# First raw-Bass version of the whole DLRM tower: embedding gather, three CIN layers over tiles in a five-engine software pipeline, and the top MLP

A Trainium2 kernel in raw Bass, reviewed for correctness before it was run.

## The reference

~~~python
import numpy as np
import jax
import jax.numpy as jnp
def _softmax(x, axis=-1):
    return jax.nn.softmax(x, axis=axis)
def _gelu(x):
    return jax.nn.gelu(x, approximate=True)
def _silu(x):
    return jax.nn.silu(x)
def _sigmoid(x):
    return jax.nn.sigmoid(x)
def _layernorm(x, axis=-1, eps=1e-05):
    m = jnp.mean(x, axis=axis, keepdims=True)
    v = jnp.var(x, axis=axis, keepdims=True)
    return (x - m) / jnp.sqrt(v + eps)
def _scatter_add(tgt, idx, src, axis=0):
    return tgt.at[idx].add(src)
def _segment_sum(src, seg, n):
    return jax.ops.segment_sum(src, seg, n)
kernel_name = 'mk_dlrm_tower_d1_rec_r8_0808de'
def setup_inputs(seed: int=0):
    np.random.seed(seed)
    _w = jnp.asarray
    def _rec_inputs():
        import jax
        import jax.numpy as jnp
        _tk = jax.random.key(seed)
        dense_ctx = jax.random.normal(jax.random.fold_in(_tk, 190), (1024, 16), jnp.float32)
        ids = jnp.stack([jax.random.randint(jax.random.fold_in(_tk, 200 + f), (1024,), 0, v, jnp.int32) for f, v in enumerate([1000, 1250, 1250, 125000, 12500, 1000, 125000, 1250, 125000, 1000, 12500, 12500, 125000, 1000, 125000, 1250, 12500, 1000, 1250, 1000, 1250, 1000, 125000, 125000, 1250, 12500, 1250, 1000, 1250, 1000, 1000, 125000, 1000, 125000, 1250, 125000, 12500, 125000, 1000])], axis=1)
        tbl_0 = 0.05 * jax.random.normal(jax.random.fold_in(_tk, 500 + 0), (1000, 16), jnp.float32)
        tbl_1 = 0.05 * jax.random.normal(jax.random.fold_in(_tk, 500 + 1), (1250, 16), jnp.float32)
        tbl_2 = 0.05 * jax.random.normal(jax.random.fold_in(_tk, 500 + 2), (1250, 16), jnp.float32)
        tbl_3 = 0.05 * jax.random.normal(jax.random.fold_in(_tk, 500 + 3), (125000, 16), jnp.float32)
        tbl_4 = 0.05 * jax.random.normal(jax.random.fold_in(_tk, 500 + 4), (12500, 16), jnp.float32)
        tbl_5 = 0.05 * jax.random.normal(jax.random.fold_in(_tk, 500 + 5), (1000, 16), jnp.float32)
        tbl_6 = 0.05 * jax.random.normal(jax.random.fold_in(_tk, 500 + 6), (125000, 16), jnp.float32)
        tbl_7 = 0.05 * jax.random.normal(jax.random.fold_in(_tk, 500 + 7), (1250, 16), jnp.float32)
        tbl_8 = 0.05 * jax.random.normal(jax.random.fold_in(_tk, 500 + 8), (125000, 16), jnp.float32)
        tbl_9 = 0.05 * jax.random.normal(jax.random.fold_in(_tk, 500 + 9), (1000, 16), jnp.float32)
        tbl_10 = 0.05 * jax.random.normal(jax.random.fold_in(_tk, 500 + 10), (12500, 16), jnp.float32)
        tbl_11 = 0.05 * jax.random.normal(jax.random.fold_in(_tk, 500 + 11), (12500, 16), jnp.float32)
        tbl_12 = 0.05 * jax.random.normal(jax.random.fold_in(_tk, 500 + 12), (125000, 16), jnp.float32)
        tbl_13 = 0.05 * jax.random.normal(jax.random.fold_in(_tk, 500 + 13), (1000, 16), jnp.float32)
        tbl_14 = 0.05 * jax.random.normal(jax.random.fold_in(_tk, 500 + 14), (125000, 16), jnp.float32)
        tbl_15 = 0.05 * jax.random.normal(jax.random.fold_in(_tk, 500 + 15), (1250, 16), jnp.float32)
        tbl_16 = 0.05 * jax.random.normal(jax.random.fold_in(_tk, 500 + 16), (12500, 16), jnp.float32)
        tbl_17 = 0.05 * jax.random.normal(jax.random.fold_in(_tk, 500 + 17), (1000, 16), jnp.float32)
        tbl_18 = 0.05 * jax.random.normal(jax.random.fold_in(_tk, 500 + 18), (1250, 16), jnp.float32)
        tbl_19 = 0.05 * jax.random.normal(jax.random.fold_in(_tk, 500 + 19), (1000, 16), jnp.float32)
        tbl_20 = 0.05 * jax.random.normal(jax.random.fold_in(_tk, 500 + 20), (1250, 16), jnp.float32)
        tbl_21 = 0.05 * jax.random.normal(jax.random.fold_in(_tk, 500 + 21), (1000, 16), jnp.float32)
        tbl_22 = 0.05 * jax.random.normal(jax.random.fold_in(_tk, 500 + 22), (125000, 16), jnp.float32)
        tbl_23 = 0.05 * jax.random.normal(jax.random.fold_in(_tk, 500 + 23), (125000, 16), jnp.float32)
        tbl_24 = 0.05 * jax.random.normal(jax.random.fold_in(_tk, 500 + 24), (1250, 16), jnp.float32)
        tbl_25 = 0.05 * jax.random.normal(jax.random.fold_in(_tk, 500 + 25), (12500, 16), jnp.float32)
        tbl_26 = 0.05 * jax.random.normal(jax.random.fold_in(_tk, 500 + 26), (1250, 16), jnp.float32)
        tbl_27 = 0.05 * jax.random.normal(jax.random.fold_in(_tk, 500 + 27), (1000, 16), jnp.float32)
        tbl_28 = 0.05 * jax.random.normal(jax.random.fold_in(_tk, 500 + 28), (1250, 16), jnp.float32)
        tbl_29 = 0.05 * jax.random.normal(jax.random.fold_in(_tk, 500 + 29), (1000, 16), jnp.float32)
        tbl_30 = 0.05 * jax.random.normal(jax.random.fold_in(_tk, 500 + 30), (1000, 16), jnp.float32)
        tbl_31 = 0.05 * jax.random.normal(jax.random.fold_in(_tk, 500 + 31), (125000, 16), jnp.float32)
        tbl_32 = 0.05 * jax.random.normal(jax.random.fold_in(_tk, 500 + 32), (1000, 16), jnp.float32)
        tbl_33 = 0.05 * jax.random.normal(jax.random.fold_in(_tk, 500 + 33), (125000, 16), jnp.float32)
        tbl_34 = 0.05 * jax.random.normal(jax.random.fold_in(_tk, 500 + 34), (1250, 16), jnp.float32)
        tbl_35 = 0.05 * jax.random.normal(jax.random.fold_in(_tk, 500 + 35), (125000, 16), jnp.float32)
        tbl_36 = 0.05 * jax.random.normal(jax.random.fold_in(_tk, 500 + 36), (12500, 16), jnp.float32)
        tbl_37 = 0.05 * jax.random.normal(jax.random.fold_in(_tk, 500 + 37), (125000, 16), jnp.float32)
        tbl_38 = 0.05 * jax.random.normal(jax.random.fold_in(_tk, 500 + 38), (1000, 16), jnp.float32)
        _rk = jax.random.fold_in(_tk, 7)
        W_top1 = 0.0606339 * jax.random.normal(jax.random.fold_in(_tk, 801), (272, 512), jnp.float32)
        W_top2 = 0.0441942 * jax.random.normal(jax.random.fold_in(_tk, 802), (512, 256), jnp.float32)
        W_top3 = 0.0625 * jax.random.normal(jax.random.fold_in(_tk, 803), (256, 1), jnp.float32)
        b_top1 = jnp.zeros((512,), jnp.float32)
        b_top2 = jnp.zeros((256,), jnp.float32)
        return (dense_ctx, ids, tbl_0, tbl_1, tbl_2, tbl_3, tbl_4, tbl_5, tbl_6, tbl_7, tbl_8, tbl_9, tbl_10, tbl_11, tbl_12, tbl_13, tbl_14, tbl_15, tbl_16, tbl_17, tbl_18, tbl_19, tbl_20, tbl_21, tbl_22, tbl_23, tbl_24, tbl_25, tbl_26, tbl_27, tbl_28, tbl_29, tbl_30, tbl_31, tbl_32, tbl_33, tbl_34, tbl_35, tbl_36, tbl_37, tbl_38, W_top1, b_top1, W_top2, b_top2, W_top3)
    dense_ctx, ids, tbl_0, tbl_1, tbl_2, tbl_3, tbl_4, tbl_5, tbl_6, tbl_7, tbl_8, tbl_9, tbl_10, tbl_11, tbl_12, tbl_13, tbl_14, tbl_15, tbl_16, tbl_17, tbl_18, tbl_19, tbl_20, tbl_21, tbl_22, tbl_23, tbl_24, tbl_25, tbl_26, tbl_27, tbl_28, tbl_29, tbl_30, tbl_31, tbl_32, tbl_33, tbl_34, tbl_35, tbl_36, tbl_37, tbl_38, W_top1, b_top1, W_top2, b_top2, W_top3 = _rec_inputs()
    def _L0_rec_setup():
        import jax, jax.numpy as jnp
        import numpy as np
        B, F0, D = (256, 39, 16)
        LAYER_SIZES = [128, 128, 128]
        key = jax.random.key(seed)
        ks = jax.random.split(key, 1 + 2 * len(LAYER_SIZES))
        inputs = jax.random.normal(ks[0], (B, F0, D), dtype=jnp.float32)
        out = {'inputs': inputs}
        field_nums = [F0]
        for i, size in enumerate(LAYER_SIZES):
            fk = field_nums[-1]
            fan_in = F0 * fk
            scale = np.sqrt(2.0 / (fan_in + size)).astype(np.float32)
            out[f'w{i}'] = jax.random.normal(ks[1 + 2 * i], (F0, fk, size), dtype=jnp.float32) * scale
            out[f'b{i}'] = jnp.zeros((size,), dtype=jnp.float32)
            field_nums.append(size // 2)
        return out
    _L0_rec_all = _L0_rec_setup()
    _L0_rec_in = {k: v for k, v in _L0_rec_all.items() if k in ('w0', 'w1', 'w2', 'b0', 'b1', 'b2')}
    del _L0_rec_all
    return {'dense_ctx': dense_ctx, 'ids': ids, 'tbl_0': tbl_0, 'tbl_1': tbl_1, 'tbl_2': tbl_2, 'tbl_3': tbl_3, 'tbl_4': tbl_4, 'tbl_5': tbl_5, 'tbl_6': tbl_6, 'tbl_7': tbl_7, 'tbl_8': tbl_8, 'tbl_9': tbl_9, 'tbl_10': tbl_10, 'tbl_11': tbl_11, 'tbl_12': tbl_12, 'tbl_13': tbl_13, 'tbl_14': tbl_14, 'tbl_15': tbl_15, 'tbl_16': tbl_16, 'tbl_17': tbl_17, 'tbl_18': tbl_18, 'tbl_19': tbl_19, 'tbl_20': tbl_20, 'tbl_21': tbl_21, 'tbl_22': tbl_22, 'tbl_23': tbl_23, 'tbl_24': tbl_24, 'tbl_25': tbl_25, 'tbl_26': tbl_26, 'tbl_27': tbl_27, 'tbl_28': tbl_28, 'tbl_29': tbl_29, 'tbl_30': tbl_30, 'tbl_31': tbl_31, 'tbl_32': tbl_32, 'tbl_33': tbl_33, 'tbl_34': tbl_34, 'tbl_35': tbl_35, 'tbl_36': tbl_36, 'tbl_37': tbl_37, 'tbl_38': tbl_38, 'W_top1': W_top1, 'b_top1': b_top1, 'W_top2': W_top2, 'b_top2': b_top2, 'W_top3': W_top3, 'L0_rec_w0': _L0_rec_in['w0'], 'L0_rec_w1': _L0_rec_in['w1'], 'L0_rec_w2': _L0_rec_in['w2'], 'L0_rec_b0': _L0_rec_in['b0'], 'L0_rec_b1': _L0_rec_in['b1'], 'L0_rec_b2': _L0_rec_in['b2']}
def reference(dense_ctx, ids, tbl_0, tbl_1, tbl_2, tbl_3, tbl_4, tbl_5, tbl_6, tbl_7, tbl_8, tbl_9, tbl_10, tbl_11, tbl_12, tbl_13, tbl_14, tbl_15, tbl_16, tbl_17, tbl_18, tbl_19, tbl_20, tbl_21, tbl_22, tbl_23, tbl_24, tbl_25, tbl_26, tbl_27, tbl_28, tbl_29, tbl_30, tbl_31, tbl_32, tbl_33, tbl_34, tbl_35, tbl_36, tbl_37, tbl_38, W_top1, b_top1, W_top2, b_top2, W_top3, L0_rec_w0, L0_rec_w1, L0_rec_w2, L0_rec_b0, L0_rec_b1, L0_rec_b2):
    import jax
    import jax.numpy as jnp
    def _L0_rec_ref(inputs, w0, w1, w2, b0, b1, b2):
        import jax, jax.numpy as jnp
        import numpy as np
        B, F0, D = (256, 39, 16)
        LAYER_SIZES = [128, 128, 128]
        x0 = inputs
        xk = inputs
        params = [(w0, b0), (w1, b1), (w2, b2)]
        n_layers = len(params)
        direct = []
        for idx, (W, b) in enumerate(params):
            z = jnp.einsum('bhd,bkd,hks->bsd', x0, xk, W) + b[None, :, None]
            z = jax.nn.relu(z)
            if idx != n_layers - 1:
                half = z.shape[1] // 2
                xk = z[:, :half, :]
                direct.append(z[:, half:, :])
            else:
                direct.append(z)
        logit = jnp.sum(jnp.concatenate(direct, axis=1), axis=-1)
        return logit
    e = jnp.stack([tbl_0[ids[:, 0]], tbl_1[ids[:, 1]], tbl_2[ids[:, 2]], tbl_3[ids[:, 3]], tbl_4[ids[:, 4]], tbl_5[ids[:, 5]], tbl_6[ids[:, 6]], tbl_7[ids[:, 7]], tbl_8[ids[:, 8]], tbl_9[ids[:, 9]], tbl_10[ids[:, 10]], tbl_11[ids[:, 11]], tbl_12[ids[:, 12]], tbl_13[ids[:, 13]], tbl_14[ids[:, 14]], tbl_15[ids[:, 15]], tbl_16[ids[:, 16]], tbl_17[ids[:, 17]], tbl_18[ids[:, 18]], tbl_19[ids[:, 19]], tbl_20[ids[:, 20]], tbl_21[ids[:, 21]], tbl_22[ids[:, 22]], tbl_23[ids[:, 23]], tbl_24[ids[:, 24]], tbl_25[ids[:, 25]], tbl_26[ids[:, 26]], tbl_27[ids[:, 27]], tbl_28[ids[:, 28]], tbl_29[ids[:, 29]], tbl_30[ids[:, 30]], tbl_31[ids[:, 31]], tbl_32[ids[:, 32]], tbl_33[ids[:, 33]], tbl_34[ids[:, 34]], tbl_35[ids[:, 35]], tbl_36[ids[:, 36]], tbl_37[ids[:, 37]], tbl_38[ids[:, 38]]], axis=1)
    z = _L0_rec_ref(e, L0_rec_w0, L0_rec_w1, L0_rec_w2, L0_rec_b0, L0_rec_b1, L0_rec_b2)
    z = z.reshape(z.shape[0], -1)
    h = jnp.concatenate([z, dense_ctx], axis=1)
    h = jnp.maximum(h @ W_top1 + b_top1, 0.0)
    h = jnp.maximum(h @ W_top2 + b_top2, 0.0)
    y = h @ W_top3
    return y
_drawn_inputs = setup_inputs
def setup_inputs(seed=0):
    import zlib
    import numpy as np
    out = dict(_drawn_inputs(seed))
    spreads = {'b_top1': (0.0, 2.0),
     'b_top2': (0.0, 2.0),
     'L0_rec_b0': (0.0, 0.339),
     'L0_rec_b1': (0.0, 0.532),
     'L0_rec_b2': (0.0, 0.8)}
    factors = {'tbl_0': 8.0,
     'tbl_1': 8.0,
     'tbl_2': 8.0,
     'tbl_3': 8.0,
     'tbl_4': 8.0,
     'tbl_5': 8.0,
     'tbl_6': 8.0,
     'tbl_7': 8.0,
     'tbl_8': 8.0,
     'tbl_9': 8.0,
     'tbl_10': 8.0,
     'tbl_11': 8.0,
     'tbl_12': 8.0,
     'tbl_13': 8.0,
     'tbl_14': 8.0,
     'tbl_15': 8.0,
     'tbl_16': 8.0,
     'tbl_17': 8.0,
     'tbl_18': 8.0,
     'tbl_19': 8.0,
     'tbl_20': 8.0,
     'tbl_21': 8.0,
     'tbl_22': 8.0,
     'tbl_23': 8.0,
     'tbl_24': 8.0,
     'tbl_25': 8.0,
     'tbl_26': 8.0,
     'tbl_27': 8.0,
     'tbl_28': 8.0,
     'tbl_29': 8.0,
     'tbl_30': 8.0,
     'tbl_31': 8.0,
     'tbl_32': 8.0,
     'tbl_33': 8.0,
     'tbl_34': 8.0,
     'tbl_35': 8.0,
     'tbl_36': 8.0,
     'tbl_37': 8.0,
     'tbl_38': 8.0,
     'L0_rec_w0': 8.0,
     'L0_rec_w1': 6.195,
     'L0_rec_w2': 4.8,
     'dense_ctx': 8.0}
    for name, (base, spread) in spreads.items():
        noise = np.random.default_rng([zlib.crc32(name.encode()), seed]).standard_normal(out[name].shape)
        drawn = base * np.exp(spread * noise) if base else spread * noise
        out[name] = jnp.asarray(drawn.astype(out[name].dtype))
    for name, factor in factors.items():
        out[name] = (out[name] * factor).astype(out[name].dtype)
    return out
~~~

## The kernel

A first version; none has passed the check yet.

The kernel gathers 39 embeddings per sample and transposes them into tiles of 512 columns (4 dims by 128 samples). It runs three compressed-interaction layers as VectorE outer products feeding TensorE matmuls. Layer 0 uses symmetry: `w0[h,k]` and `w0[k,h]` are summed so that only 20 cyclic shifts are needed, three per chunk. The engines run a hand-synchronised pipeline in which step t does layers 1 and 2 of tile t, layer 0 of tile t+1 and the transposes of tile t+2, with a runtime loop for the steady part. The direct halves are reduced over the embedding dims, and a three-matmul MLP produces `y`.

~~~python
from contextlib import ExitStack
import concourse.bass as bass
from concourse import mybir
F32 = mybir.dt.float32
I32 = mybir.dt.int32
ALU = mybir.AluOpType
ACT = mybir.ActivationFunctionType
AX_X = mybir.AxisListType.X
P = 128
FIELDS = 39
DIM = 16
SHIFTS = FIELDS // 2 + 1
SPC = P // FIELDS
ROWS0 = SPC * FIELDS
CHUNKS0 = -(-SHIFTS // SPC)
XROWS = FIELDS + CHUNKS0 * SPC - 1
UNITS = 128
HALF = UNITS // 2
CHUNKS = (FIELDS + 1) // 2
N = 512
DPT = N // P
TPB = DIM // DPT
PAIRS = CHUNKS // 2
PAIRS0 = -(-CHUNKS0 // 2)
PER_STEP = 2 * PAIRS + PAIRS0
SLOTS = 6
LOADS = 5
CPL = CHUNKS // LOADS
AHEAD = 2
class Tile:
    def __init__(self, first, turn=None):
        self.first, self.turn = first, turn
    def plus(self, n):
        return Tile(self.first + n, self.turn)
    def count(self, each, offset=0):
        fixed = each * self.first + offset
        return fixed if self.turn is None else self.turn * (each * TPB) + fixed
    def blocks(self, each=1, offset=0):
        fixed = each * (self.first // TPB) + offset
        return fixed if self.turn is None else self.turn * each + fixed
    def visits(self, ring, each=1, offset=0):
        fixed = each * (self.first // ring) + offset
        return fixed if self.turn is None else self.turn * (each * TPB // ring) + fixed
def wait(eng, semaphore, value):
    if not isinstance(value, int) or value > 0:
        eng.wait_ge(semaphore, value)
def build_kernel(nc, dense_ctx, ids, tables, W_top1, b_top1, W_top2, b_top2, W_top3,
                 w0, w1, w2, b0, b1, b2, y):
    B = ids.shape[0]
    BLOCKS = B // P
    TILES = BLOCKS * TPB
    CTX = dense_ctx.shape[1]
    T1 = W_top1.shape[1]
    T2 = W_top2.shape[1]
    M1, M2 = T1 // P, T2 // P
    LOOP0 = AHEAD
    TURNS = (TILES - 2 * AHEAD) // TPB
    WEIGHT_LOADS = 13
    x_rows = nc.dram_tensor("x_rows", (TILES, XROWS, N), F32, kind="Internal").ap()
    w0_k = nc.dram_tensor("w0_k", (FIELDS, XROWS, UNITS), F32, kind="Internal").ap()
    w0_h = nc.dram_tensor("w0_h", (XROWS, FIELDS, UNITS), F32, kind="Internal").ap()
    with ExitStack() as ctx:
        def sb(name, shape, dt=F32):
            return ctx.enter_context(nc.sbuf_tensor(name, shape, dt))
        def bank(name):
            return ctx.enter_context(nc.psum_tensor(name, [P, N], F32))
        def sem(name):
            return ctx.enter_context(nc.semaphore(name))
        ident = sb("ident", [P, P])
        w0s = sb("w0s", [P, CHUNKS0, UNITS])
        w1s = sb("w1s", [P, CHUNKS, UNITS])
        w2s = sb("w2s", [P, CHUNKS, UNITS])
        bias = sb("bias", [P, 3])
        bias_t1 = sb("bias_t1", [P, M1])
        bias_t2 = sb("bias_t2", [P, M2])
        wt1 = sb("wt1", [P, 2, T1])
        wt1c = sb("wt1c", [CTX, T1])
        wt2 = sb("wt2", [P, M1, T2])
        wt3 = sb("wt3", [P, M2])
        ctx_rows = sb("ctx_rows", [P, BLOCKS, CTX])
        idx_all = sb("idx_all", [P, BLOCKS, FIELDS], I32)
        idx = sb("idx", [P, FIELDS], I32)
        gathered = sb("gathered", [P, FIELDS, DIM])
        emb = sb("emb", [P, SPC, FIELDS * DIM])
        xt = sb("xt", [FIELDS, 2, N])
        x_shift = sb("x_shift", [ROWS0, CHUNKS0, N])
        x_rep = sb("x_rep", [P, 2, CHUNKS, N])
        prod = sb("prod", [P, SLOTS, 2, N])
        w0a, w0b = (prod[:, slot].rearrange("p a n -> p (a n)")[:, 0:CHUNKS0 * UNITS]
                    .rearrange("p (c s) -> p c s", s=UNITS) for slot in range(2))
        flat = x_rep[:].rearrange("p a c n -> p (a c n)")
        h1 = flat[:, 0:M1 * B].rearrange("p (m n) -> p m n", m=M1)
        h2 = flat[:, M1 * B:(M1 + M2) * B].rearrange("p (m n) -> p m n", m=M2)
        ctx_t = flat[0:CTX, (M1 + M2) * B:(M1 + M2 + 1) * B]
        y_row = flat[0:1, (M1 + M2 + 1) * B:(M1 + M2 + 2) * B]
        direct01 = sb("direct01", [P, TPB, N])
        direct2 = sb("direct2", [P, TPB, N])
        sum01 = sb("sum01", [P, B])
        sum2 = sb("sum2", [P, B])
        z = [bank("z_even"), bank("z_odd")]
        x0_bank = [bank("x0_even"), bank("x0_odd")]
        x1_bank = bank("x1_bank")
        x2_bank = bank("x2_bank")
        mlp = [bank("mlp_even"), bank("mlp_odd")]
        s_w0_ext = sem("w0_extended")
        s_w0_load = sem("w0_loaded")
        s_w0_zero = sem("w0_zeroed")
        s_w0 = sem("w0_ready")
        s_w12_zero = sem("w12_zeroed")
        s_w = sem("weights_loaded")
        s_ident0 = sem("ident_zeroed")
        s_ident = sem("ident_ready")
        s_ids = sem("ids_loaded")
        s_idx = sem("idx_ready")
        s_gather = sem("gather_landed")
        s_emb = sem("emb_ready")
        s_x0 = sem("x0_transposed")
        s_xt = sem("xt_ready")
        s_stored = sem("x_rows_stored")
        s_shift = sem("x_shift_loaded")
        s_rep = [[sem(f"x_rep_loaded_{p}_{g}") for g in range(LOADS)] for p in range(2)]
        s_prod = sem("prod_ready")
        s_used = sem("prod_used")
        s_x1 = sem("x1_ready")
        s_x2 = sem("x2_ready")
        s_d01 = sem("direct01_ready")
        s_d2 = sem("direct2_ready")
        s_sum01 = sem("sum01_ready")
        s_sum2 = sem("sum2_ready")
        s_ctx_t = sem("ctx_transposed")
        s_ctx = sem("ctx_ready")
        s_mm = sem("mlp_bank_full")
        s_act = sem("mlp_bank_read")
        s_out = sem("y_stored")
        def products(t, layer):
            if t.turn is None and t.first < 0:
                return 0
            last = t.turn is None and t.first == TILES - 1
            skipped = PAIRS0 if last and layer == 2 else 0
            return t.count(PER_STEP, PAIRS0 + {1: 0, 0: PAIRS, 2: PAIRS + PAIRS0}[layer] - skipped)
        def first_slot(t, layer):
            return products(Tile(t.first), layer) % SLOTS
        def stage(t, layer):
            if t.turn is None and t.first < 0:
                return 0
            last = t.turn is None and t.first == TILES - 1
            return t.count(3, {1: 1, 0: 2, 2: 3}[layer] - (1 if last and layer == 2 else 0))
        def z_of(t, layer):
            return z[stage(Tile(t.first), layer) % 2]
        def steps(eng, body):
            for t in range(-AHEAD, LOOP0):
                body(Tile(t))
            with eng.Fori(0, TURNS) as turn:
                for k in range(TPB):
                    body(Tile(LOOP0 + k, turn))
            for t in range(LOOP0 + TURNS * TPB, TILES):
                body(Tile(t))
        def has_layers12(t):
            return t.turn is not None or t.first >= 0
        def has_layer0(t):
            return t.turn is not None or -1 <= t.first < TILES - 1
        def has_transposes(t):
            return t.turn is not None or t.first < TILES - AHEAD
        block = ctx.enter_context(nc.Block())
        @block.sync
        def _(sp):
            sp.dma_start(idx_all[:], ids.rearrange("(b p) f -> p b f", p=P)).then_inc(s_ids, 16)
            sp.dma_start(w0_k[:, 0:FIELDS, :], w0).then_inc(s_w0_ext, 16)
            sp.dma_start(w0_k[:, FIELDS:, :], w0[:, 0:XROWS - FIELDS, :]).then_inc(s_w0_ext, 16)
            sp.dma_start(w0_h[0:FIELDS, :, :], w0).then_inc(s_w0_ext, 16)
            sp.dma_start(w0_h[FIELDS:, :, :], w0[0:XROWS - FIELDS, :, :]).then_inc(s_w0_ext, 16)
            sp.wait_ge(s_w0_ext, 64)
            sp.wait_ge(s_w0_zero, 2)
            kf = w0_k.rearrange("h k s -> (h k) s")
            hf = w0_h.rearrange("h k s -> (h k) s")
            for r in range(SPC):
                n = CHUNKS0 - (SPC * (CHUNKS0 - 1) + r >= SHIFTS)
                rows = slice(FIELDS * r, FIELDS * (r + 1))
                sp.dma_start(w0a[rows, 0:n, :], bass.AP(
                    tensor=kf.tensor, offset=r * UNITS,
                    ap=[[(XROWS + 1) * UNITS, FIELDS], [SPC * UNITS, n], [1, UNITS]])).then_inc(s_w0_load, 16)
                c0 = 1 if r == 0 else 0
                sp.dma_start(w0b[rows, c0:n, :], bass.AP(
                    tensor=hf.tensor, offset=(SPC * c0 + r) * FIELDS * UNITS,
                    ap=[[(FIELDS + 1) * UNITS, FIELDS], [SPC * FIELDS * UNITS, n - c0],
                        [1, UNITS]])).then_inc(s_w0_load, 16)
            whole = (CHUNKS - 1) * P
            sp.wait_ge(s_w12_zero, 2)
            for w, ws in ((w1, w1s), (w2, w2s)):
                rows = w.rearrange("h k s -> (h k) s")
                sp.dma_start(ws[:, 0:CHUNKS - 1, :],
                             rows[0:whole].rearrange("(c p) s -> p c s", p=P)).then_inc(s_w, 16)
                sp.dma_start(ws[0:HALF, CHUNKS - 1, :], rows[whole:]).then_inc(s_w, 16)
            for n, b in enumerate((b0, b1, b2)):
                sp.dma_start(bias[:, n:n + 1], b.rearrange("(s a) -> s a", a=1)).then_inc(s_w, 16)
            sp.dma_start(bias_t1[:], b_top1.rearrange("(m p) -> p m", p=P), allow_slow_non_contiguous=True).then_inc(s_w, 16)
            sp.dma_start(bias_t2[:], b_top2.rearrange("(m p) -> p m", p=P), allow_slow_non_contiguous=True).then_inc(s_w, 16)
            sp.dma_start(wt1[:], W_top1[0:2 * P].rearrange("(c p) m -> p c m", p=P)).then_inc(s_w, 16)
            sp.dma_start(wt1c[:], W_top1[2 * P:]).then_inc(s_w, 16)
            sp.dma_start(wt2[:], W_top2.rearrange("(c p) m -> p c m", p=P)).then_inc(s_w, 16)
            sp.dma_start(wt3[:], W_top3.rearrange("(c p) a -> p (c a)", p=P), allow_slow_non_contiguous=True).then_inc(s_w, 16)
            sp.dma_start(ctx_rows[:], dense_ctx.rearrange("(b p) c -> p b c", p=P)).then_inc(s_w, 16)
            def source(row, first, pattern):
                return bass.AP(tensor=row.tensor, offset=row.offset + first * N, ap=pattern)
            def body(t):
                if has_layer0(t):
                    nxt = t.plus(1)
                    par = nxt.first % 2
                    stored = sp.snap(nxt.count(32, 32))
                    read = [sp.snap(products(t.plus(-1), 2) + (g + 1) * (CPL // 2)) for g in range(LOADS)]
                    wait(sp, s_stored, stored)
                    row = x_rows[nxt.count(1)] if nxt.turn is None else x_rows[bass.ds(nxt.count(1), 1)]
                    for g in range(LOADS):
                        if t.turn is not None or t.first >= 1:
                            wait(sp, s_prod, read[g])
                        for half in range(2):
                            src = source(row, 2 * CPL * g + half, [[0, HALF], [2 * N, CPL], [1, N]])
                            sp.dma_start(x_rep[HALF * half:HALF * (half + 1), par, CPL * g:CPL * (g + 1), :],
                                         src).then_inc(s_rep[par][g], 16)
                if has_transposes(t):
                    nxt = t.plus(AHEAD)
                    row = x_rows[nxt.count(1)] if nxt.turn is None else x_rows[bass.ds(nxt.count(1), 1)]
                    wait(sp, s_xt, nxt.count(1, 1))
                    now = xt[:, nxt.first % 2, :]
                    sp.dma_start(source(row, 0, [[N, FIELDS], [1, N]]), now).then_inc(s_stored, 16)
                    sp.dma_start(source(row, FIELDS, [[N, XROWS - FIELDS], [1, N]]),
                                 now[0:XROWS - FIELDS, :]).then_inc(s_stored, 16)
                    stored, read = sp.snap(nxt.count(32, 32)), sp.snap(products(t, 0) + PAIRS0)
                    wait(sp, s_stored, stored)
                    if has_layer0(t):
                        wait(sp, s_prod, read)
                    for r in range(SPC):
                        src = source(row, r, [[N, FIELDS], [SPC * N, CHUNKS0], [1, N]])
                        sp.dma_start(x_shift[FIELDS * r:FIELDS * (r + 1), :, :], src).then_inc(s_shift, 16)
            steps(sp, body)
            sp.wait_ge(s_w0_load, 16 * 2 * SPC)
            sp.wait_ge(s_out, 16)
        @block.gpsimd
        def _(pool):
            def gather(b):
                if not isinstance(b, int) or b >= 1:
                    pool.wait_ge(s_emb, b * 1)
                src = idx_all[:, b, :] if isinstance(b, int) else idx_all[:, bass.ds(b, 1), :]
                nc.gpsimd.tensor_copy(idx[:], src).then_inc(s_idx, 1)
                pool.wait_ge(s_idx, b + 1)
                landed = pool.snap(b * (16 * FIELDS) + 16 * FIELDS)
                for f in range(FIELDS):
                    nc.gpsimd.indirect_dma_start(
                        gathered[:, f, :], None, tables[f],
                        bass.IndirectOffsetOnAxis(ap=idx[:, f:f + 1], axis=0)).then_inc(s_gather, 16)
                pool.wait_ge(s_gather, landed)
            pool.wait_ge(s_ids, 16)
            gather(0)
            pool.wait_ge(s_ident0, 1)
            nc.gpsimd.affine_select(out=ident[:], in_=ident[:], compare_op=ALU.not_equal, fill=1.0, base=0,
                                    pattern=[[-1, P]], channel_multiplier=1).then_inc(s_ident, 1)
            gather(1)
            with pool.Fori(2, BLOCKS) as b:
                gather(b)
        @block.scalar
        def _(act):
            act.wait_ge(s_w, 16 * WEIGHT_LOADS)
            def relu(out, z_rows, b):
                return nc.scalar.activation(out, z_rows, ACT.Relu, bias=b)
            def body(t):
                if has_transposes(t):
                    nxt = t.plus(AHEAD)
                    if nxt.first % TPB == 0:
                        wait(act, s_gather, nxt.blocks(16 * FIELDS, 16 * FIELDS))
                        wait(act, s_x0, nxt.count(1))
                        nc.scalar.copy(emb[:], gathered[:].rearrange("p f d -> p (f d)").unsqueeze(1)
                                       .to_broadcast([P, SPC, FIELDS * DIM])).then_inc(s_emb, 1)
                    wait(act, s_x0, nxt.count(1, 1))
                    wait(act, s_stored, nxt.count(32, -32))
                    nc.scalar.copy(xt[:, nxt.first % 2, :],
                                   x0_bank[nxt.first % 2][0:FIELDS, :]).then_inc(s_xt, 1)
                if has_layers12(t):
                    zz = z_of(t, 1)
                    wait(act, s_used, products(t, 1) + PAIRS)
                    relu(x2_bank[0:HALF, :], zz[0:HALF, :], bias[0:HALF, 1:2]).then_inc(s_x2, 1)
                    relu(x2_bank[HALF:P, :], zz[0:HALF, :], bias[0:HALF, 1:2]).then_inc(s_x2, 1)
                    if t.first % TPB == 0:
                        wait(act, s_sum01, t.blocks())
                    relu(direct01[HALF:P, t.first % TPB, :], zz[HALF:P, :],
                         bias[HALF:P, 1:2]).then_inc(s_d01, 1)
                if has_layer0(t):
                    nxt = t.plus(1)
                    zz = z_of(t, 0)
                    wait(act, s_used, products(t, 0) + PAIRS0)
                    relu(x1_bank[0:HALF, :], zz[0:HALF, :], bias[0:HALF, 0:1]).then_inc(s_x1, 1)
                    relu(x1_bank[HALF:P, :], zz[0:HALF, :], bias[0:HALF, 0:1]).then_inc(s_x1, 1)
                    if nxt.first % TPB == 0:
                        wait(act, s_sum01, nxt.blocks())
                    relu(direct01[0:HALF, nxt.first % TPB, :], zz[HALF:P, :],
                         bias[HALF:P, 0:1]).then_inc(s_d01, 1)
                if has_layers12(t):
                    zz = z_of(t, 2)
                    wait(act, s_used, products(t, 2) + PAIRS)
                    if t.first % TPB == 0:
                        wait(act, s_sum2, t.blocks())
                    relu(direct2[:, t.first % TPB, :], zz[:], bias[:, 2:3]).then_inc(s_d2, 1)
            steps(act, body)
            act.wait_ge(s_ctx_t, 1)
            for half in range(B // N):
                nc.scalar.copy(ctx_t[:, half * N:(half + 1) * N], mlp[half][0:CTX, :]).then_inc(s_ctx, 1)
            n = 0
            for half in range(B // N):
                for m in range(M1):
                    act.wait_ge(s_mm, n + 1)
                    relu(h1[:, m, half * N:(half + 1) * N], mlp[n % 2][:], bias_t1[:, m:m + 1]).then_inc(s_act, 1)
                    n += 1
                for m in range(M2):
                    act.wait_ge(s_mm, n + 1)
                    relu(h2[:, m, half * N:(half + 1) * N], mlp[n % 2][:], bias_t2[:, m:m + 1]).then_inc(s_act, 1)
                    n += 1
                act.wait_ge(s_mm, n + 1)
                nc.scalar.copy(y_row[:, half * N:(half + 1) * N], mlp[n % 2][0:1, :]).then_inc(s_act, 1)
                n += 1
            act.wait_ge(s_act, n)
            act.dma_start(y.rearrange("b a -> a b"), y_row).then_inc(s_out, 16)
            act.wait_ge(s_out, 16)
        @block.vector
        def _(dve):
            for w in (w0a, w0b):
                nc.vector.memset(w, 0.0).then_inc(s_w0_zero, 1)
            for w in (w1s, w2s):
                nc.vector.memset(w[HALF:P, CHUNKS - 1, :], 0.0).then_inc(s_w12_zero, 1)
            nc.vector.memset(ident[:], 0.0).then_inc(s_ident0, 1)
            dve.wait_ge(s_w0_load, 16 * 2 * SPC)
            nc.vector.tensor_tensor(w0s[0:ROWS0], w0a[0:ROWS0], w0b[0:ROWS0], ALU.add).then_inc(s_w0, 1)
            dve.wait_ge(s_w0, 1)
            def product(t, layer, j, xk, x0, rows):
                slot = (first_slot(t, layer) + j) % SLOTS
                wait(dve, s_used, products(t, layer) + (j + 1 - SLOTS))
                width = x0.shape[1]
                nc.vector.tensor_tensor(prod[0:rows, slot, 0:width, :],
                                        xk[0:rows, :].unsqueeze(1).to_broadcast([rows, width, N]),
                                        x0, ALU.mult).then_inc(s_prod, 1)
            def layer12(t, layer, xk, pairs):
                par = t.first % 2
                for j in pairs:
                    if layer == 1 and (2 * j) % CPL == 0:
                        g = 2 * j // CPL
                        dve.wait_ge(s_rep[par][g], t.visits(2, 32, 32))
                    product(t, layer, j, xk, x_rep[:, par, 2 * j:2 * j + 2, :], P)
            def add_dims(out, direct, t, done):
                b = t.blocks()
                cols = out[:, b * P:(b + 1) * P] if t.turn is None else out[:, bass.ds(b * P, P)]
                nc.vector.tensor_reduce(cols, direct[:].rearrange("p t (d b) -> p b (t d)", d=DPT),
                                        AX_X, ALU.add).then_inc(done, 1)
            def body(t):
                if has_layers12(t):
                    dve.wait_ge(s_x1, t.count(2, 2))
                    layer12(t, 1, x1_bank, range(PAIRS))
                if has_layer0(t):
                    nxt = t.plus(1)
                    dve.wait_ge(s_xt, nxt.count(1, 1))
                    dve.wait_ge(s_shift, nxt.count(16 * SPC, 16 * SPC))
                    for j in range(PAIRS0):
                        c = slice(2 * j, min(2 * j + 2, CHUNKS0))
                        product(t, 0, j, x0_bank[nxt.first % 2], x_shift[:, c, :], ROWS0)
                if has_layers12(t):
                    dve.wait_ge(s_x2, t.count(2, 2))
                    layer12(t, 2, x2_bank, range(3))
                    if t.first % TPB == TPB - 1:
                        dve.wait_ge(s_d01, t.count(2, 2))
                        add_dims(sum01, direct01, t, s_sum01)
                    layer12(t, 2, x2_bank, range(3, PAIRS))
                    if t.first % TPB == TPB - 1:
                        dve.wait_ge(s_d2, t.count(1, 1))
                        add_dims(sum2, direct2, t, s_sum2)
            steps(dve, body)
        @block.tensor
        def _(pe):
            pe.wait_ge(s_ident, 1)
            pe.wait_ge(s_w0, 1)
            pe.wait_ge(s_w, 16 * WEIGHT_LOADS)
            def layer(t, which, weights, rows, j, chunks, last):
                zz = z_of(t, which)
                pe.wait_ge(s_prod, products(t, which) + (j + 1))
                slot = (first_slot(t, which) + j) % SLOTS
                for i, c in enumerate(chunks):
                    mm = nc.tensor.matmul(zz[:], weights[0:rows, c, :], prod[0:rows, slot, i, :],
                                          start=(c == 0), stop=(c == last))
                mm.then_inc(s_used, 1)
            def body(t):
                if has_layers12(t):
                    wait(pe, s_d01, t.count(2, 1))
                    for j in range(PAIRS // 2):
                        layer(t, 1, w1s, P, j, (2 * j, 2 * j + 1), CHUNKS - 1)
                if has_transposes(t):
                    nxt = t.plus(AHEAD)
                    if nxt.first % TPB == 0:
                        wait(pe, s_emb, nxt.blocks(1, 1))
                    wait(pe, s_prod, products(t.plus(-1), 0) + PAIRS0 if has_layers12(t) else 0)
                    out = x0_bank[nxt.first % 2]
                    for i in range(DPT):
                        d = nxt.first % TPB * DPT + i
                        rows = emb[:].rearrange("p r (f d) -> p (r f) d", d=DIM)[:, :, d]
                        mm = nc.tensor.transpose(out[0:ROWS0, i * P:(i + 1) * P], rows, ident[:])
                    mm.then_inc(s_x0, 1)
                if has_layers12(t):
                    for j in range(PAIRS // 2, PAIRS):
                        layer(t, 1, w1s, P, j, (2 * j, 2 * j + 1), CHUNKS - 1)
                if has_layer0(t):
                    if has_layers12(t):
                        wait(pe, s_d2, t.count(1))
                    for j in range(PAIRS0):
                        layer(t, 0, w0s, ROWS0, j, range(2 * j, min(2 * j + 2, CHUNKS0)), CHUNKS0 - 1)
                if has_layers12(t):
                    if has_layer0(t):
                        wait(pe, s_d01, t.count(2, 2))
                    else:
                        wait(pe, s_d2, t.count(1))
                    for j in range(PAIRS):
                        layer(t, 2, w2s, P, j, (2 * j, 2 * j + 1), CHUNKS - 1)
            steps(pe, body)
            for b in range(BLOCKS):
                mm = nc.tensor.transpose(mlp[b * P // N][0:CTX, b * P % N:b * P % N + P], ctx_rows[:, b, :], ident[:])
            mm.then_inc(s_ctx_t, 1)
            pe.wait_ge(s_ctx, 2)
            pe.wait_ge(s_sum01, BLOCKS)
            pe.wait_ge(s_sum2, BLOCKS)
            n = 0
            for half in range(B // N):
                cols = slice(half * N, (half + 1) * N)
                for m in range(M1):
                    pe.wait_ge(s_act, n - 1) if n >= 2 else None
                    units = slice(m * P, (m + 1) * P)
                    nc.tensor.matmul(mlp[n % 2][:], wt1[:, 0, units], sum01[:, cols], start=True, stop=False)
                    nc.tensor.matmul(mlp[n % 2][:], wt1[:, 1, units], sum2[:, cols], start=False, stop=False)
                    nc.tensor.matmul(mlp[n % 2][:], wt1c[:, units], ctx_t[:, cols], start=False,
                                     stop=True).then_inc(s_mm, 1)
                    n += 1
                h1_done = n
                for m in range(M2):
                    pe.wait_ge(s_act, h1_done)
                    for c in range(M1):
                        mm = nc.tensor.matmul(mlp[n % 2][:], wt2[:, c, m * P:(m + 1) * P], h1[:, c, cols],
                                              start=(c == 0), stop=(c == M1 - 1))
                    mm.then_inc(s_mm, 1)
                    n += 1
                pe.wait_ge(s_act, n)
                for c in range(M2):
                    mm = nc.tensor.matmul(mlp[n % 2][0:1, :], wt3[:, c:c + 1], h2[:, c, cols],
                                          start=(c == 0), stop=(c == M2 - 1))
                mm.then_inc(s_mm, 1)
                n += 1
def kernel(**inputs):
    import numpy as np
    import concourse.bacc as bacc
    from concourse.bass_utils import run_bass_kernel_spmd
    tables = [f"tbl_{f}" for f in range(FIELDS)]
    rest = ["W_top1", "b_top1", "W_top2", "b_top2", "W_top3",
            "L0_rec_w0", "L0_rec_w1", "L0_rec_w2", "L0_rec_b0", "L0_rec_b1", "L0_rec_b2"]
    nc = bacc.Bacc("TRN2", target_bir_lowering=False, num_devices=1)
    arrays, aps = {}, {}
    for name in ["dense_ctx", "ids"] + tables + rest:
        a = np.ascontiguousarray(inputs[name])
        arrays["in_" + name] = a
        aps[name] = nc.dram_tensor("in_" + name, a.shape, mybir.dt.from_np(a.dtype), kind="ExternalInput").ap()
    y = nc.dram_tensor("y", (inputs["ids"].shape[0], 1), F32, kind="ExternalOutput").ap()
    build_kernel(nc, aps["dense_ctx"], aps["ids"], [aps[t] for t in tables], *[aps[n] for n in rest], y)
    result = run_bass_kernel_spmd(nc, [arrays], core_ids=[0])
    return result.results[0]["y"]
~~~

## The check

The check is the build for the chip, then a run in the instruction-level simulator with its race detector on. The run must end, and the outputs must be finite and agree with the reference within bounds. The ways it can end:

A. it passes
B. a data race: two accesses to the same memory (SBUF, PSUM or DRAM) that nothing orders, a PSUM bank conflict among them
C. a semaphore race: a wait that different increments can meet, or an increment or clear that is not ordered with a wait and can change what the wait sees
D. deadlock or hang: instructions wait on each other for ever, whether the build finds the cycle, the simulator stops, or the run times out
E. NaN or inf turns up in an output or on the way
F. wrong values: finite, but they differ from the reference by more than the check allows
G. a read of memory that was never written or still holds another tile's data, or an access out of bounds
H. the build refuses the kernel: no space, an operand or instruction that the hardware rules do not allow, or a check of the builder such as low-precision accumulation
I. the chip stops the program with an error

## The review, before the run

Constants: TILES=32, TPB=4, TURNS=7, PAIRS=10, PAIRS0=4, PER_STEP=24, SLOTS=6. Steps -2..1 are unrolled, 2..29 looped, and 30 and 31 unrolled.

**Startup weight loads (least trust).** SP increments `s_w` by 16 for each of these DMAs:
- `w1s` and `w2s`, two each: 4
- three biases: 7
- `bias_t1`, `bias_t2`: 9
- `wt1`, `wt1c`: 11
- `wt2`, `wt3`: 13
- `ctx_rows`: 14

The total is 224. The code says `WEIGHT_LOADS = 13`, and both `act.wait_ge(s_w, 16 * WEIGHT_LOADS)` and the same wait on `pe` ask for 208. No other line waits on `s_w`.

All fourteen DMAs are in flight together with no wait between them. The Trainium skill's DMA page says completion is not FIFO per issuing engine, and that early completions of one DMA can fill the count meant for another. So 208 can be met by any thirteen of the loads, or by partial sums over all fourteen. The small `ctx_rows` load can stand in for the large `w2s` or `wt2` load. Even if the loads did finish in order, the 208 wait would not order the `ctx_rows` write with the tail transpose that reads `ctx_rows[:, b, :]`. The wait itself is ambiguous, and it is reached before any such read.

**Other DMA semaphores.** Each of these but ACT's wait on `s_stored` is awaited at a count with nothing later in flight.
- `s_w0_ext`: 64 of 64. `s_w0_load`: 96 of 96.
- `s_gather`: 624 per block; `gather(b)` waits `s_emb` ≥ b, so the next block cannot mix in.
- `s_stored`: SP waits 32(n+1) straight after issuing tile n's two stores, so ACT's `nxt.count(32, -32)` is exact.
- `s_shift`: 48 per tile; the next load is held by `products(t, 0) + PAIRS0`.
- `s_rep[par][g]`: 32 per visit; the reload waits for the layer 2 products that last read the group.

**z banks.** Stages 3t+1, 3t+2 and 3t+3 alternate between two banks.
- Layer 1 waits `s_d01` ≥ 2t+1, which is layer 0 of step t-1.
- Layer 0 waits `s_d2` ≥ t.
- Layer 2 waits `s_d01` ≥ 2t+2.
- The last tile has no layer 0, so it waits `s_d2` ≥ 31, which matches stage 93. Safe.

**x0/x1/x2 banks.** The transposes wait for layer 0 products of tile t, and DVE made those only after `s_xt`, so ACT's read is covered too. Rewrites of x1 and x2 follow `s_used` counts that come after DVE's last reads. Safe.

**prod slots.** Product p waits `s_used` ≥ p-5. A turn makes 96 products, divisible by 6. The `w0a`/`w0b` alias in slots 0 and 1 is released by `dve.wait_ge(s_w0, 1)`. Safe.

**direct01/direct2.** ACT waits `s_sum01` and `s_sum2` at block starts. DVE adds after 2t+2 and t+1. No cycle: the layer 1 direct write comes before layer 0's in ACT order.

**Deadlock.** Steps -2, -1 and 0 and the block boundaries were traced; each wait is met by an earlier step or an earlier point of the same step.

**Layouts.** The largest layer 0 row is 38+18+2=58, below 59. Shift 20 has zero weight. In layer 1, row 39 wraps to row 0 against zeroed weights. The reduce view merges t and d at step 128. Sum rows match the concatenation order.

**MLP tail.** `s_act` ≥ n-1 frees bank n-2, and `h1_done` covers h1. The overlay on `x_rep` follows the last `s_used`. Safe.

**Space.** SBUF needs about 192 KiB of roughly 208 usable, and all eight PSUM banks are used. `idx_all[:, bass.ds(b, 1), :]` keeps a unit dim against `idx[:]`, a small build risk, as is the dynamic AP offset in `source`.

**Numerics.** Everything is fp32, and ids stay below 2^24. No unwritten read was found.

Chances: A 4%, B 19%, C 62%, D 3%, E 1%, F 2%, G 2%, H 6%, I 1%.

Forecast: C.

## The result

The version failed with a semaphore race.

~~~text
SemaphoreRace: Activation (I-937) waits for semaphore $105 weights_loaded >= 208, which can be met by SP (I-66) (incremented it to 16), SP (I-67) (incremented it to 32), SP (I-68) (incremented it to 48), SP (I-69) (incremented it to 64), SP (I-70) (incremented it to 80), SP (I-71) (incremented it to 96), SP (I-72) (incremented it to 112), SP (I-73) (incremented it to 128), SP (I-74) (incremented it to 144), SP (I-75) (incremented it to 160), SP (I-76) (incremented it to 176), SP (I-77) (incremented it to 192), SP (I-78) (incremented it to 208) and also by SP (I-67) (incremented it to 32), SP (I-68) (incremented it to 48), SP (I-69) (incremented it to 64), SP (I-70) (incremented it to 80), SP (I-71) (incremented it to 96), SP (I-72) (incremented it to 112), SP (I-73) (incremented it to 128), SP (I-74) (incremented it to 144), SP (I-75) (incremented it to 160), SP (I-76) (incremented it to 176), SP (I-77) (incremented it to 192), SP (I-78) (incremented it to 208), SP (I-79) (incremented it to 224): on hardware the wait may pass after either.
~~~

## The repair

A later version passed the same check. Against the failing version:

~~~diff
--- before.py
+++ after.py
@@ -55,7 +55,7 @@
     M1, M2 = T1 // P, T2 // P
     LOOP0 = AHEAD
     TURNS = (TILES - 2 * AHEAD) // TPB
-    WEIGHT_LOADS = 13
+    WEIGHT_LOADS = 14
     x_rows = nc.dram_tensor("x_rows", (TILES, XROWS, N), F32, kind="Internal").ap()
     w0_k = nc.dram_tensor("w0_k", (FIELDS, XROWS, UNITS), F32, kind="Internal").ap()
     w0_h = nc.dram_tensor("w0_h", (XROWS, FIELDS, UNITS), F32, kind="Internal").ap()
@@ -206,13 +206,10 @@
                 if has_layer0(t):
                     nxt = t.plus(1)
                     par = nxt.first % 2
-                    stored = sp.snap(nxt.count(32, 32))
-                    read = [sp.snap(products(t.plus(-1), 2) + (g + 1) * (CPL // 2)) for g in range(LOADS)]
-                    wait(sp, s_stored, stored)
                     row = x_rows[nxt.count(1)] if nxt.turn is None else x_rows[bass.ds(nxt.count(1), 1)]
                     for g in range(LOADS):
                         if t.turn is not None or t.first >= 1:
-                            wait(sp, s_prod, read[g])
+                            wait(sp, s_prod, products(t.plus(-1), 2) + (g + 1) * (CPL // 2))
                         for half in range(2):
                             src = source(row, 2 * CPL * g + half, [[0, HALF], [2 * N, CPL], [1, N]])
                             sp.dma_start(x_rep[HALF * half:HALF * (half + 1), par, CPL * g:CPL * (g + 1), :],
@@ -223,12 +220,11 @@
                     wait(sp, s_xt, nxt.count(1, 1))
                     now = xt[:, nxt.first % 2, :]
                     sp.dma_start(source(row, 0, [[N, FIELDS], [1, N]]), now).then_inc(s_stored, 16)
+                    if has_layer0(t):
+                        wait(sp, s_prod, products(t, 0) + PAIRS0)
                     sp.dma_start(source(row, FIELDS, [[N, XROWS - FIELDS], [1, N]]),
                                  now[0:XROWS - FIELDS, :]).then_inc(s_stored, 16)
-                    stored, read = sp.snap(nxt.count(32, 32)), sp.snap(products(t, 0) + PAIRS0)
-                    wait(sp, s_stored, stored)
-                    if has_layer0(t):
-                        wait(sp, s_prod, read)
+                    wait(sp, s_stored, nxt.count(32, 32))
                     for r in range(SPC):
                         src = source(row, r, [[N, FIELDS], [SPC * N, CHUNKS0], [1, N]])
                         sp.dma_start(x_shift[FIELDS * r:FIELDS * (r + 1), :, :], src).then_inc(s_shift, 16)
@@ -243,12 +239,16 @@
                 src = idx_all[:, b, :] if isinstance(b, int) else idx_all[:, bass.ds(b, 1), :]
                 nc.gpsimd.tensor_copy(idx[:], src).then_inc(s_idx, 1)
                 pool.wait_ge(s_idx, b + 1)
-                landed = pool.snap(b * (16 * FIELDS) + 16 * FIELDS)
+                if not isinstance(b, int):
+                    pool.reg_add(landed, landed, 16 * FIELDS)
                 for f in range(FIELDS):
                     nc.gpsimd.indirect_dma_start(
                         gathered[:, f, :], None, tables[f],
                         bass.IndirectOffsetOnAxis(ap=idx[:, f:f + 1], axis=0)).then_inc(s_gather, 16)
-                pool.wait_ge(s_gather, landed)
+                pool.wait_ge(s_gather, 16 * FIELDS * (b + 1) if isinstance(b, int) else
+                             pool.snap(landed, min_val=16 * FIELDS, max_val=16 * FIELDS * BLOCKS))
+            landed = pool.alloc_register("landed")
+            pool.reg_mov(landed, 2 * 16 * FIELDS)
             pool.wait_ge(s_ids, 16)
             gather(0)
             pool.wait_ge(s_ident0, 1)
~~~

## Which parts matter

Each of these was run through the same check:

- only the part of the repair at lines 58 to 58 (from `WEIGHT_LOADS = 13`) of the failing version: passed the check
- only the part of the repair at lines 215 to 215 (from `wait(sp, s_prod, read[g])`) of the failing version: failed with a semaphore race, as before
- only the part of the repair at lines 226 to 231 (from `sp.dma_start(source(row, FIELDS, [[N, XROWS - FIELDS], [1, N]]),`) of the failing version: failed with a semaphore race, as before
- only the part of the repair at lines 251 to 251 (from `pool.wait_ge(s_gather, landed)`) of the failing version: failed with a semaphore race, as before

## Why

The cause is one constant, `WEIGHT_LOADS = 13`. SP issues fourteen DMAs that each end in `.then_inc(s_w, 16)`:

- four for `w1s` and `w2s`, two per trip of the `for w, ws` loop;
- three for `bias`;
- one each for `bias_t1`, `bias_t2`, `wt1`, `wt1c`, `wt2`, `wt3` and `ctx_rows`.

That is 14 × 16 = 224. Both waits on the semaphore, `act.wait_ge(s_w, 16 * WEIGHT_LOADS)` and `pe.wait_ge(s_w, 16 * WEIGHT_LOADS)`, ask for 13 × 16 = 208.

SP waits on nothing between the fourteen DMAs, so all can be in flight together and nothing fixes the order in which they finish. A count of 208 then means "thirteen loads' worth", not which thirteen.

The tool's message gives two such sets. The first is I-66 to I-78, which leaves out I-79, the increment to 224. The second is I-67 to I-79, which leaves out I-66. The fourteen consecutive numbers match the fourteen DMAs in code order. By that match I-66 is the main `w1s` load and I-79 is the `ctx_rows` load. After the wait passes, the wait itself therefore does not prove that the `w1s` or the `ctx_rows` load has landed. The message names only the Activation wait; the PE wait has the same value.

The repair line is `WEIGHT_LOADS = 14`. Both waits become 224, the sum of all increments. Only all fourteen completions can meet that, so one set remains. This cures the fault and does not merely quiet the checker, because the wait now covers every buffer the loads fill. The run of this line alone passed.

The rest of the diff is not needed for this check. Three other parts were each run alone and failed as before:

- the SP wait with `products` written inline in place of `read[g]`;
- the reordering of the `s_prod` and `s_stored` waits around the second `x_rows` store;
- the new `s_gather` wait at line 251, with the `landed` register allocated and set before the first gather.

Removing the three lines above the `x_rep` loop (`stored`, `read` and the `s_stored` wait) has no listed run of its own, and neither has replacing `landed = pool.snap(...)` by `pool.reg_add`. The run with the constant alone kept those lines and passed.

The evidence does not settle what those other edits gain. It also does not show whether the checker would next have reported the PE wait; the message holds one finding.

## On a chip

It could do harm: the Trainium skill's page "DMA: Bandwidth & Descriptors" says DMA completion is not FIFO per issuing engine, so 208 may be reached while one load, or parts of several, have not landed. ScalarE could then use stale biases with no error raised. How often this would happen is not shown, and by the code the first read of `bias` comes only after a gather, transposes and the layer 0 products.

## The review in hindsight

The review forecast C and found the line. The deciding step was to list every DMA that increments `s_w`, reach "The total is 224", and set it against the 208 that both waits ask for.

It then took the second necessary step, that the fourteen loads are unordered among themselves. Hence "208 can be met by any thirteen of the loads", which is the form of the tool's message. It also separated the ambiguous wait from the `ctx_rows` read, and chose the one the checker reported.

The other DMA semaphores it called safe raised nothing in the run with the constant alone. The small build risk it noted for `bass.ds(b, 1)` did not appear either. No real flaw in the deciding steps to name.

## What to carry to other kernels

When several DMAs share one semaphore, count the `then_inc` lines, loops expanded, and compare the sum with every wait on it. A wait for less than the sum of all increments that may have been issued by then does not say which transfers have landed, unless the issuing engine waited for the counted ones before it issued the rest, because DMAs from one engine need not finish in issue order. Derive a hand-kept count such as `WEIGHT_LOADS` from the code that issues the loads, or recount it whenever a load is added.
